# A change to a kernel

A Trainium2 kernel in raw Bass. Each change is traced through the code before it is run; then its result is given, and at the end why.

## The inputs

From the reference program:

~~~python
kernel_name = 'mk_conv_seq_d1_conv_nchw256_r4_8aa79f'
~~~

The reference program's inputs, by name, type and shape:

~~~text
x: float32 [16, 64, 16, 16]
L0_conv_norm1_g: float32 [64]
L0_conv_norm1_b: float32 [64]
L0_conv_in_w: float32 [192, 64]
L0_conv_in_b: float32 [192]
L0_conv_out_w: float32 [64, 64]
L0_conv_out_b: float32 [64]
L0_conv_proj_w: float32 [64, 64]
L0_conv_proj_b: float32 [64]
L0_conv_norm2_g: float32 [64]
L0_conv_norm2_b: float32 [64]
L0_conv_fc1_w: float32 [256, 64]
L0_conv_fc1_b: float32 [256]
L0_conv_fc2_w: float32 [64, 256]
L0_conv_fc2_b: float32 [64]
~~~

## The kernel

This version passes the check below. Parts that the changes do not touch are left out, as marked.

~~~python
from contextlib import ExitStack
import numpy as np
import concourse.bass as bass
from concourse import mybir
F32 = mybir.dt.float32
F32R = mybir.dt.float32r
ALU = mybir.AluOpType
ACT = mybir.ActivationFunctionType
AX = mybir.AxisListType
B, C, HH, WW = 16, 64, 16, 16
WIN, SHIFT = 8, 4
HEADS = 8
D = C // HEADS
HIDDEN = 4 * C
EPS = 1e-6
P = 128
TOK = HH * WW
TILES = B // 2
L = WIN * WIN
PAIRS = TOK // L
BLK = TOK // P
GRP = BLK * 2
M2 = HIDDEN // P
STEP = 2 * TOK
STEPS = TILES // 2
ALL = TILES * TOK
NV = 12
G1, B1, BQ, OUTB, PROJB, G2, B2, FC2B, FC1B = 0, 1, 2, 5, 6, 7, 8, 9, 10
NM = 12
EARLY = P + NM + NV + 3 * C
LATE = P + HIDDEN + M2 * C + 2 * P
def swin_block_kernel(nc, x_tok_d, x_ch_d, early_d, late_d, out_d):
    ctx = ExitStack()
    with ctx:
        def sb(name, shape, dtype=F32):
            return ctx.enter_context(nc.sbuf_tensor(name, shape, dtype))
        def bank(name):
            return ctx.enter_context(nc.psum_tensor(name, [P, 512], F32))
        def sem(name):
            return ctx.enter_context(nc.semaphore(name))
        x_tok = sb("x_tok", [P, ALL])
        x_ch = sb("x_ch", [P, ALL])
        early = sb("early", [P, EARLY])
        late = sb("late", [P, LATE])
        ident = early[:, 0:P]
        half_mask = early[:, P:P + 2]
        head_mask = early[:, P + 2:P + 2 + HEADS]
        row_mask = early[:, P + 10:P + 12]
        vec = early[:, P + NM:P + NM + NV]
        w_in_t = early[:, P + NM + NV:EARLY]
        perm_v = late[:, 0:P]
        w_fc1_t = late[:, P:P + HIDDEN]
# ... lines 53 to 56 left out
        b_qkv = sb("b_qkv", [P, 4])
        w_out = sb("w_out", [P, 2, C])
        b_out = sb("b_out", [P, 1])
        w_fc1 = sb("w_fc1", [P, 2, HIDDEN])
        b_fc1 = sb("b_fc1", [P, M2])
        stats1 = sb("stats1", [P, 2, GRP, 6])
        mv1 = sb("mv1", [P, 2, GRP, 2])
# ... lines 64 to 84 left out
        recip_x = sb("recip_x", [P, PAIRS * HEADS, 2 * D])
        recip_t = sb("recip_t", [P, 512])
        attn = sb("attn", [P, PAIRS, 2, L])
        y_tile = sb("y_tile", [P, 2, TOK])
        y_all = sb("y_all", [P, ALL])
        z_all = sb("z_all", [P, ALL])
        hidden = sb("hidden", [P, 2, 4, STEP])
        result = sb("result", [P, 2, STEP])
        ps_s = [bank("ps_s0"), bank("ps_s1")]
        ps_pt = bank("ps_pt")
        ps_u = [bank("ps_u0"), bank("ps_u1")]
        ps_m0, ps_m1, ps_m2 = bank("ps_m0"), bank("ps_m1"), bank("ps_m2")
        ps_h = [ps_s[0], ps_s[1], ps_pt, ps_m0]
        ps_f = ps_u
        s_early, s_late = sem("s_early"), sem("s_late")
        s_xtok, s_xch = [sem(f"s_xtok{i}") for i in range(4)], sem("s_xch")
        s_ident = sem("s_ident")
        s_zero, s_wqkv, s_bps, s_bias, s_lps, s_latew = (
            sem("s_zero"), sem("s_wqkv"), sem("s_bps"), sem("s_bias"), sem("s_lps"), sem("s_latew"))
# ... lines 104 to 107 left out
        s_scores, s_max, s_shifted, s_exp, s_sum, s_pt, s_ptsb, s_pv = (
            sem("s_scores"), sem("s_max"), sem("s_shifted"), sem("s_exp"), sem("s_sum"), sem("s_pt"),
            sem("s_ptsb"), sem("s_pv"))
        s_recip, s_recx, s_r, s_rsb, s_attn, s_proj, s_y, s_ycopy, s_yt = (
            sem("s_recip"), sem("s_recx"), sem("s_r"), sem("s_rsb"), sem("s_attn"), sem("s_proj"),
            sem("s_y"), sem("s_ycopy"), sem("s_yt"))
        s_st2, s_mv2, s_var2, s_rstd2, s_zhat, s_zt, s_z = (
            sem("s_st2"), sem("s_mv2"), sem("s_var2"), sem("s_rstd2"), sem("s_zhat"), sem("s_zt"), sem("s_z"))
        s_fc1, s_gelu, s_fc2, s_res = sem("s_fc1"), sem("s_gelu"), sem("s_fc2"), sem("s_res")
        s_out = [sem(f"s_out{s}") for s in range(STEPS)]
        XTOK = [(0, 1), (1, 2), (2, 4), (4, 8)]
        def xtok_load(k):
            return next(i for i, (a, b) in enumerate(XTOK) if a <= k < b)
        def tile_ok(k):
            return not isinstance(k, int) or 0 <= k < TILES
        def later(k, n):
            return not isinstance(k, int) or k >= n
        def all_tiles(eng, first, tile):
            for t in range(first, TILES):
                tile(t, t % 2)
        block = ctx.enter_context(nc.Block())
        @block.sync
        def _(sp):
            a, b = XTOK[0]
            sp.dma_start(x_tok[:, a * TOK:b * TOK], x_tok_d[:, a * TOK:b * TOK]).then_inc(s_xtok[0], 16)
            for i in range(1, 4):
                a, b = XTOK[i]
                sp.dma_start(x_tok[:, a * TOK:b * TOK], x_tok_d[:, a * TOK:b * TOK]).then_inc(s_xtok[i], 16)
            sp.dma_start(late[:], late_d).then_inc(s_late, 16)
            sp.dma_start(x_ch[:], x_ch_d).then_inc(s_xch, 16)
            for s in range(STEPS):
                sp.wait_ge(s_res, s + 1)
                sp.dma_start(out_d[:, s * STEP:(s + 1) * STEP], result[:, s % 2, :]).then_inc(s_out[s], 16)
            for s in range(STEPS):
                sp.wait_ge(s_out[s], 16)
        @block.tensor
        def _(pe):
            def scores(k, b, p):
                if p == 0:
                    pe.wait_ge(s_kmask, k + 1)
                    pe.wait_ge(s_qkch, 3 * k + 3)
                if later(k * PAIRS + p, 2):
                    pe.wait_ge(s_exp, k * PAIRS + p - 1)
                nc.tensor.matmul(ps_s[p % 2][:], q_bd[:, b, p, :],
                                 k_mask[:, b, p].rearrange("q h j -> q (h j)"),
                                 start=True, stop=True).then_inc(s_scores, 1)
            def shift_scores(k, b, p):
                if not later(k * PAIRS + p, 1):
                    pe.wait_ge(s_ident, 1)
                pe.wait_ge(s_max, k * PAIRS + p + 1)
                nc.tensor.matmul(ps_s[p % 2][:], minus_ident[:],
                                 row_max[:, p % 2, :].unsqueeze(2).to_broadcast([P, HEADS, L]),
                                 start=False, stop=True, skip_group_check=True).then_inc(s_shifted, 1)
            def transpose_probs(k, b, p):
                pe.wait_ge(s_exp, k * PAIRS + p + 1)
                if later(k * PAIRS + p, 1):
                    pe.wait_ge(s_ptsb, k * PAIRS + p)
                for hp in range(4):
                    ins = nc.tensor.transpose(ps_pt[:, hp * P:(hp + 1) * P],
                                              probs[:, p % 2, hp * P:(hp + 1) * P], ident)
                ins.then_inc(s_pt, 1)
            def weigh_values(k, b, p):
                pe.wait_ge(s_ptsb, k * PAIRS + p + 1)
                if p == 0:
                    pe.wait_ge(s_vz, 2 * k + 2)
                    if later(k, 2):
                        pe.wait_ge(s_attn, k - 1)
                for hp in range(4):
                    ins = nc.tensor.matmul(ps_u[b][32 * hp:32 * hp + 32, p * P:(p + 1) * P],
                                           v_z[:, b, p, 32 * hp:32 * hp + 32],
                                           probs_t[:, p % 2, hp * P:(hp + 1) * P],
                                           start=True, stop=True, tile_position=(0, 32 * hp))
                ins.then_inc(s_pv, 1)
            def x_transpose(k, b):
                pe.wait_ge(s_xhat, k + 1)
                if later(k, 1):
                    pe.wait_ge(s_vz, 2 * k)
                for n in range(BLK):
                    ins = nc.tensor.transpose(ps_m0[:, n * P:(n + 1) * P],
                                              xhat[:, b, n * P:(n + 1) * P], ident)
                ins.then_inc(s_x1, 1)
            def project_qk(k, b):
                pe.wait_ge(s_xn, k + 1)
                for i in range(2):
                    ins = nc.tensor.matmul(ps_m0[:, i * TOK:(i + 1) * TOK], w_qkv[:, i, :], xn[:, b, :],
                                           start=True, stop=True)
                ins.then_inc(s_qk, 1)
            def project_v(k, b):
                pe.wait_ge(s_qkch, 3 * k + 3)
                nc.tensor.matmul(ps_m0[:, 0:TOK], w_qkv[:, 2, :], xn[:, b, :],
                                 start=True, stop=True).then_inc(s_v, 1)
            def v_transpose(k, b):
                pe.wait_ge(s_vch, k + 1)
                if not later(k, 1):
                    pe.wait_ge(s_late, 16)
                for p in range(PAIRS):
                    ins = nc.tensor.transpose(ps_m0[:, p * P:(p + 1) * P],
                                              v_ch[:, p].rearrange("q u j -> q (u j)"), perm_v)
                ins.then_inc(s_vt, 1)
            def recip_transpose(k, b):
                pe.wait_ge(s_recx, k + 1)
                if later(k, 2):
                    pe.wait_ge(s_z, k - 1)
                for p in range(PAIRS):
                    ins = nc.tensor.transpose(
                        ps_m1[:, p * P:(p + 1) * P],
                        recip_x[:, p * HEADS:(p + 1) * HEADS, :].rearrange("q h e -> q (h e)"), ident)
                ins.then_inc(s_r, 1)
            def project_out(k, b):
                pe.wait_ge(s_attn, k + 1)
                if not later(k, 1):
                    pe.wait_ge(s_latew, 4)
                if later(k, 1):
                    pe.wait_ge(s_zhat, k)
                for w in range(2):
                    ins = nc.tensor.matmul(ps_m2[C * w:C * w + C, 0:TOK], w_out[:, w, :], attn[:, :, w, :],
                                           start=True, stop=True)
                ins.then_inc(s_proj, 1)
            def y_transpose(k, b):
                pe.wait_ge(s_y, k + 1)
                for n in range(BLK):
                    ins = nc.tensor.transpose(ps_m2[:, n * P:(n + 1) * P],
                                              y_tile[:, b, n * P:(n + 1) * P], ident)
                ins.then_inc(s_yt, 1)
            def z_transpose(k, b):
                pe.wait_ge(s_zhat, k + 1)
                pe.wait_ge(s_rsb, k + 1 + tile_ok(k + 1))
                for n in range(BLK):
                    ins = nc.tensor.transpose(ps_m1[:, n * P:(n + 1) * P],
                                              zhat[:, b, n * P:(n + 1) * P], ident)
                ins.then_inc(s_zt, 1)
            def fc1(s):
                pe.wait_ge(s_z, 2 * s + 2)
                for n in range(4):
                    w, m = n // M2, n % M2
                    if s >= 1:
                        pe.wait_ge(s_gelu, 4 * (s - 1) + n + 1)
                    nc.tensor.matmul(ps_h[n][:], w_fc1[:, w, m * P:(m + 1) * P],
                                     z_all[:, s * STEP:(s + 1) * STEP], start=True, stop=True).then_inc(s_fc1, 1)
            def fc2(s):
                if s >= 2:
                    pe.wait_ge(s_res, s - 1)
                for m in range(M2):
                    for w in range(2):
                        n = w * M2 + m
                        pe.wait_ge(s_gelu, 4 * s + n + 1)
                        ins = nc.tensor.matmul(ps_f[s % 2][C * w:C * w + C, :], w_fc2_t[:, m * C:(m + 1) * C],
                                               hidden[:, s % 2, n, :], start=(m == 0), stop=(m == M2 - 1))
                ins.then_inc(s_fc2, 1)
            def tile(t, b):
                last = isinstance(t, int) and t == TILES - 1
                for p in range(PAIRS):
                    nk, nb, np_ = (t, b, p + 1) if p + 1 < PAIRS else (t + 1, 1 - b, 0)
                    more = not (last and p == PAIRS - 1)
                    if more:
                        scores(nk, nb, np_)
                    transpose_probs(t, b, p)
                    if p >= 1:
                        weigh_values(t, b, p - 1)
                    elif tile_ok(t - 1):
                        weigh_values(t - 1, 1 - b, PAIRS - 1)
                    if p == 0:
                        if tile_ok(t + 1):
                            project_qk(t + 1, 1 - b)
                        if tile_ok(t - 1):
                            recip_transpose(t - 1, 1 - b)
                    if p == 1 and tile_ok(t + 1):
                        project_v(t + 1, 1 - b)
                    if p == 2:
                        if tile_ok(t + 1):
                            v_transpose(t + 1, 1 - b)
                        if tile_ok(t - 1):
                            project_out(t - 1, 1 - b)
                    if p == 3:
                        if tile_ok(t - 2):
                            z_transpose(t - 2, b)
                        if tile_ok(t + 2):
                            x_transpose(t + 2, b)
                        if tile_ok(t - 1):
                            y_transpose(t - 1, 1 - b)
                    if more:
                        shift_scores(nk, nb, np_)
# ... lines 290 to 304 left out
            for m in range(M2):
                ins = nc.tensor.matmul(ps_u[1][:, C + 1 + m:C + 2 + m], w_fc1_t[0:C, m * P:(m + 1) * P],
                                       vec[0:C, B2:B2 + 1], start=True, stop=True)
            ins.then_inc(s_lps, 1)
            v_transpose(0, 0)
            scores(0, 0, 0)
            shift_scores(0, 0, 0)
            x_transpose(1, 1)
            all_tiles(pe, 0, tile)
            weigh_values(TILES - 1, 1, PAIRS - 1)
            fc1(0)
            recip_transpose(TILES - 1, 1)
# ... lines 317 to 328 left out
        def _(dve):
            def bn_stats(k, b, groups, src, stats_b, s_st):
                for n in groups:
                    nc.vector.bn_stats(stats_b[:, b, n, :], src[:, n * C:(n + 1) * C]).then_inc(s_st, 1)
            def bn_aggr(k, b, stats_b, mv_b, s_st, s_mv):
                dve.wait_ge(s_st, GRP * k + GRP)
                for n in range(GRP):
                    ins = nc.vector.bn_aggr(mv_b[:, b, n, :], stats_b[:, b, n, :])
                ins.then_inc(s_mv, 1)
            def normalise(k, b, dst, src, mv_b, rstd_b, s_done):
                for n in range(GRP):
                    ins = nc.vector.tensor_scalar(dst[:, b, n * C:(n + 1) * C], src[:, n * C:(n + 1) * C],
                                                  mv_b[:, b, n, 0:1], rstd_b[:, b, n:n + 1],
                                                  op0=ALU.subtract, op1=ALU.mult)
                ins.then_inc(s_done, 1)
            def x_of(k):
                return x_tok[:, bass.ds(k * TOK, TOK)]
            def ln1_stats(k, b):
                if isinstance(k, int):
                    dve.wait_ge(s_xtok[xtok_load(k)], 16)
                bn_stats(k, b, range(GRP), x_of(k), stats1, s_st1)
            def ln1_aggr(k, b):
                if later(k, 2):
                    dve.wait_ge(s_rstd1, k - 1)
                bn_aggr(k, b, stats1, mv1, s_st1, s_mv1)
            def ln1_apply(k, b):
                dve.wait_ge(s_rstd1, k + 1)
                if later(k, 2):
                    dve.wait_ge(s_x1, k - 1)
                normalise(k, b, xhat, x_of(k), mv1, rstd1, s_xhat)
            def ln2_stats(k, b):
                dve.wait_ge(s_yt, k + 1)
                bn_stats(k, b, range(GRP), ps_m2[:, 0:TOK], stats2, s_st2)
                bn_aggr(k, b, stats2, mv2, s_st2, s_mv2)
            def ln2_apply(k, b):
                dve.wait_ge(s_rstd2, k + 1)
                normalise(k, b, zhat, ps_m2[:, 0:TOK], mv2, rstd2, s_zhat)
            def find_max(k, b, p):
                dve.wait_ge(s_scores, k * PAIRS + p + 1)
                if later(k * PAIRS + p, 2):
                    dve.wait_ge(s_shifted, k * PAIRS + p - 1)
                nc.vector.tensor_reduce(row_max[:, p % 2, :], ps_s[p % 2][:].rearrange("q (h j) -> q h j", h=HEADS),
                                        axis=AX.X, op=ALU.max).then_inc(s_max, 1)
            def sum_rows(k, b, p):
                dve.wait_ge(s_exp, k * PAIRS + p + 1)
                nc.vector.tensor_reduce(row_sum[:, b, p, :],
                                        probs[:, p % 2, :].rearrange("q (h j) -> q h j", h=HEADS),
                                        axis=AX.X, op=ALU.add).then_inc(s_sum, 1)
            def reciprocal(k, b):
                dve.wait_ge(s_sum, PAIRS * k + PAIRS)
                if later(k, 1):
                    dve.wait_ge(s_recx, k)
                nc.vector.reciprocal(recip[:], row_sum[:, b].rearrange("q p h -> q (p h)")).then_inc(s_recip, 1)
            def normalise_attn(k, b):
                dve.wait_ge(s_pv, PAIRS * k + PAIRS)
                dve.wait_ge(s_rsb, k + 1)
                if later(k, 1):
                    dve.wait_ge(s_proj, k)
                nc.vector.tensor_tensor(attn[:].rearrange("q p w i -> q (p w i)"), ps_u[b][:], recip_t[:],
                                        op=ALU.mult).then_inc(s_attn, 1)
            def residual(k, b):
                dve.wait_ge(s_proj, k + 1)
                if not later(k, 1):
                    dve.wait_ge(s_xch, 16)
                    dve.wait_ge(s_latew, 6)
                if later(k, 2):
                    dve.wait_ge(s_yt, k - 1)
                    dve.wait_ge(s_ycopy, k - 1)
                nc.vector.scalar_tensor_tensor(y_tile[:, b, :], ps_m2[:, 0:TOK], b_out[:, 0:1],
                                               x_ch[:, bass.ds(k * TOK, TOK)],
                                               op0=ALU.add, op1=ALU.add).then_inc(s_y, 1)
            def finish(s):
                dve.wait_ge(s_fc2, s + 1)
                dve.wait_ge(s_ycopy, 2 * s + 2)
                if s >= 2:
                    dve.wait_ge(s_out[s - 2], 16)
                nc.vector.scalar_tensor_tensor(result[:, s % 2, :], ps_f[s % 2][:], vec[:, FC2B:FC2B + 1],
                                               y_all[:, s * STEP:(s + 1) * STEP],
                                               op0=ALU.add, op1=ALU.add).then_inc(s_res, 1)
            def tile(t, b):
                last = isinstance(t, int) and t == TILES - 1
                for p in range(PAIRS):
                    if p + 1 < PAIRS:
                        find_max(t, b, p + 1)
                    elif not last:
                        find_max(t + 1, 1 - b, 0)
                    if p == 2 and tile_ok(t - 1):
                        normalise_attn(t - 1, 1 - b)
                    if p == 3 and tile_ok(t - 1):
                        residual(t - 1, 1 - b)
                    sum_rows(t, b, p)
                    if p == 0 and tile_ok(t - 2):
                        ln2_stats(t - 2, b)
                    if p == 1 and tile_ok(t - 2):
                        ln2_apply(t - 2, b)
                    if p == 2 and tile_ok(t + 2):
                        ln1_apply(t + 2, b)
                    if p == 3:
                        if tile_ok(t + 3):
                            ln1_stats(t + 3, 1 - b)
                        reciprocal(t, b)
                        if tile_ok(t + 3):
                            ln1_aggr(t + 3, 1 - b)
# ... lines 432 to 443 left out
            nc.vector.tensor_scalar(b_qkv[:, 3:4], b_qkv[:, 0:1], float(D) ** -0.5, None,
                                    op0=ALU.mult).then_inc(s_bias, 1)
            nc.vector.tensor_scalar(minus_ident[:], ident, -1.0, None, op0=ALU.mult).then_inc(s_ident, 1)
            ln1_stats(1, 1)
            ln1_aggr(1, 1)
            dve.wait_ge(s_late, 16)
            for w in range(2):
                nc.vector.tensor_scalar(w_fc1[:, w, :], w_fc1_t, vec[:, G2:G2 + 1], half_mask[:, w:w + 1],
                                        op0=ALU.mult, op1=ALU.mult).then_inc(s_latew, 1)
            ln1_apply(1, 1)
            dve.wait_ge(s_lps, 1)
            for w in range(2):
                nc.vector.tensor_scalar(w_out[:, w, :], ps_u[1][:, 0:C], row_mask[:, w:w + 1], None,
                                        op0=ALU.mult).then_inc(s_latew, 1)
            nc.vector.tensor_tensor(b_out[:], ps_u[1][:, C:C + 1], vec[:, PROJB:PROJB + 1],
                                    op=ALU.add).then_inc(s_latew, 1)
            nc.vector.tensor_tensor(b_fc1[:], ps_u[1][:, C + 1:C + 1 + M2], vec[:, FC1B:FC1B + M2],
                                    op=ALU.add).then_inc(s_latew, 1)
            find_max(0, 0, 0)
            ln1_stats(2, 0)
            ln1_aggr(2, 0)
            all_tiles(dve, 0, tile)
            ln2_stats(TILES - 2, 0)
            normalise_attn(TILES - 1, 1)
            ln2_apply(TILES - 2, 0)
            residual(TILES - 1, 1)
            finish(0)
            ln2_stats(TILES - 1, 1)
            ln2_apply(TILES - 1, 1)
            for s in range(1, STEPS):
                finish(s)
        @block.scalar
        def _(act):
            def evacuate_xn(k, b):
                act.wait_ge(s_x1, k + 1)
                if later(k, 2):
                    act.wait_ge(s_v, k - 1)
                nc.scalar.activation(xn[:, b, :], ps_m0[:, 0:TOK], ACT.Copy).then_inc(s_xn, 1)
            def evacuate_qk(k, b):
                act.wait_ge(s_qk, k + 1)
                if later(k, 2):
                    act.wait_ge(s_scores, PAIRS * k - PAIRS)
                for w in range(2):
                    r = slice(C * w, C * w + C)
                    nc.scalar.activation(q_bd[r, b, :, w * L:(w + 1) * L],
                                         ps_m0[r, 0:TOK].rearrange("q (p i) -> q p i", p=PAIRS),
                                         ACT.Identity, bias=b_qkv[r, 3:4], scale=float(D) ** -0.5).then_inc(s_qkch, 1)
                if later(k, 2):
                    act.wait_ge(s_kmask, k - 1)
                nc.scalar.activation(k_ch[:, b, :], ps_m0[:, TOK:2 * TOK], ACT.Identity,
                                     bias=b_qkv[:, 1:2]).then_inc(s_qkch, 1)
            def evacuate_v(k, b):
                act.wait_ge(s_v, k + 1)
                nc.scalar.activation(v_ch[:], ps_m0[:, 0:TOK].rearrange("q (p i) -> q p i", p=PAIRS)
                                     .unsqueeze(2).to_broadcast([P, PAIRS, 2, L]),
                                     ACT.Identity, bias=b_qkv[:, 2:3]).then_inc(s_vch, 1)
            def evacuate_vt(k, b):
                act.wait_ge(s_vt, k + 1)
                if later(k, 2):
                    act.wait_ge(s_pv, PAIRS * k - PAIRS)
                for u in range(2):
                    r = slice(L * u, L * u + L)
                    c = slice(2 * D * u, 2 * D * u + 2 * D)
                    nc.scalar.activation(
                        v_z[r, b].rearrange("q p (a e) -> q (p a) e", e=4 * D)[:, :, c],
                        ps_m0[r, :].rearrange("q (b e) -> q b e", e=4 * D)[:, :, c],
                        ACT.Copy).then_inc(s_vz, 1)
            def exponentiate(k, b, p):
                act.wait_ge(s_shifted, k * PAIRS + p + 1)
                if later(k * PAIRS + p, 2):
                    act.wait_ge(s_pt, k * PAIRS + p - 1)
                    act.wait_ge(s_sum, k * PAIRS + p - 1)
                nc.scalar.activation(probs[:, p % 2, :], ps_s[p % 2][:], ACT.Exp).then_inc(s_exp, 1)
            def evacuate_pt(k, b, p):
                act.wait_ge(s_pt, k * PAIRS + p + 1)
                if later(k * PAIRS + p, 2):
                    act.wait_ge(s_pv, k * PAIRS + p - 1)
                nc.scalar.activation(probs_t[:, p % 2, :], ps_pt[:], ACT.Copy).then_inc(s_ptsb, 1)
            def evacuate_r(k, b):
                act.wait_ge(s_r, k + 1)
                if later(k, 1):
                    act.wait_ge(s_attn, k)
                nc.scalar.activation(recip_t[:], ps_m1[:], ACT.Copy).then_inc(s_rsb, 1)
            def evacuate_z(k, b):
                act.wait_ge(s_zt, k + 1)
                nc.scalar.activation(z_all[:, bass.ds(k * TOK, TOK)], ps_m1[:, 0:TOK], ACT.Copy).then_inc(s_z, 1)
            def gelu(s):
                for n in range(4):
                    act.wait_ge(s_fc1, 4 * s + n + 1)
                    if s >= 2:
                        act.wait_ge(s_fc2, s - 1)
                    nc.scalar.activation(hidden[:, s % 2, n, :], ps_h[n][:], ACT.Gelu,
                                         bias=b_fc1[:, n % M2:n % M2 + 1]).then_inc(s_gelu, 1)
            def tile(t, b):
                last = isinstance(t, int) and t == TILES - 1
                for p in range(PAIRS):
                    evacuate_pt(t, b, p)
                    if p + 1 < PAIRS:
                        exponentiate(t, b, p + 1)
                    elif not last:
                        exponentiate(t + 1, 1 - b, 0)
                    if p == 0:
                        if tile_ok(t + 1):
                            evacuate_qk(t + 1, 1 - b)
                        if tile_ok(t - 1):
                            evacuate_r(t - 1, 1 - b)
                    if p == 1 and tile_ok(t + 1):
                        evacuate_v(t + 1, 1 - b)
                    if p == 2 and tile_ok(t + 1):
                        evacuate_vt(t + 1, 1 - b)
                    if p == 3:
                        if tile_ok(t - 2):
                            evacuate_z(t - 2, b)
                        if tile_ok(t + 2):
                            evacuate_xn(t + 2, b)
            act.dma_start(early[:], early_d).then_inc(s_early, 16)
            evacuate_xn(0, 0)
            act.wait_ge(s_bias, 2)
            act.wait_ge(s_zero, 3)
            evacuate_qk(0, 0)
            evacuate_v(0, 0)
            evacuate_vt(0, 0)
            exponentiate(0, 0, 0)
            evacuate_xn(1, 1)
            all_tiles(act, 0, tile)
            act.wait_ge(s_latew, 6)
            evacuate_r(TILES - 1, 1)
            gelu(0)
            evacuate_z(TILES - 2, 0)
# ... lines 573 to 577 left out
        def _(pool):
            def rstd(k, b, mv_b, var_b, rstd_b, s_mv, s_var, s_rstd):
                pool.wait_ge(s_mv, k + 1)
                nc.gpsimd.tensor_scalar(var_b[:, b, :], mv_b[:, b, :, 1], 1.0, EPS,
                                        op0=ALU.mult, op1=ALU.add).then_inc(s_var, 1)
                pool.wait_ge(s_var, k + 1)
                nc.gpsimd.tensor_tensor(rstd_b[:, b, :], var_b[:, b, :], minus_half[:],
                                        op=ALU.pow).then_inc(s_rstd, 1)
            def rstd_1(k, b):
                rstd(k, b, mv1, var1, rstd1, s_mv1, s_var1, s_rstd1)
            def rstd_2(k, b):
                rstd(k, b, mv2, var2, rstd2, s_mv2, s_var2, s_rstd2)
            def mask_k(k, b):
                pool.wait_ge(s_qkch, 3 * k + 3)
                if not later(k, 1):
                    pool.wait_ge(s_early, 16)
                if later(k, 2):
                    pool.wait_ge(s_scores, PAIRS * k - PAIRS)
                for h in range(HEADS):
                    ins = nc.gpsimd.tensor_scalar(k_mask[:, b, :, h, :],
                                                  k_ch[:, b, :].rearrange("q (p j) -> q p j", p=PAIRS),
                                                  head_mask[:, h:h + 1], 0.0, op0=ALU.mult, op1=ALU.add)
                ins.then_inc(s_kmask, 1)
            def expand_recip(k, b):
                pool.wait_ge(s_recip, k + 1)
                if later(k, 1):
                    pool.wait_ge(s_r, k)
                nc.gpsimd.tensor_scalar(recip_x[:], recip[:].unsqueeze(2).to_broadcast([P, PAIRS * HEADS, 2 * D]),
                                        1.0, 0.0, op0=ALU.mult, op1=ALU.add).then_inc(s_recx, 1)
            def copy_y(k, b):
                pool.wait_ge(s_y, k + 1)
                nc.gpsimd.tensor_scalar(y_all[:, bass.ds(k * TOK, TOK)], y_tile[:, b, :], 1.0, 0.0,
                                        op0=ALU.mult, op1=ALU.add).then_inc(s_ycopy, 1)
            def tile(t, b):
                if tile_ok(t - 1):
                    expand_recip(t - 1, 1 - b)
                if tile_ok(t + 2):
                    rstd_1(t + 2, b)
                if tile_ok(t - 2):
                    rstd_2(t - 2, b)
                if tile_ok(t + 1):
                    mask_k(t + 1, 1 - b)
                if tile_ok(t - 1):
                    copy_y(t - 1, 1 - b)
            nc.gpsimd.memset(minus_half[:], -0.5).then_inc(s_zero, 1)
            nc.gpsimd.memset(q_bd[:], 0.0).then_inc(s_zero, 1)
            nc.gpsimd.memset(v_z[:], 0.0).then_inc(s_zero, 1)
            pool.wait_ge(s_zero, 1)
            rstd_1(0, 0)
            rstd_1(1, 1)
            mask_k(0, 0)
            all_tiles(pool, 0, tile)
            rstd_2(TILES - 2, 0)
            expand_recip(TILES - 1, 1)
            copy_y(TILES - 1, 1)
            rstd_2(TILES - 1, 1)
def kernel(**inputs):
    import concourse.bacc as bacc
# ... lines 636 to 639 left out
    x_ch = xr.transpose(0, 2, 1, 3, 5, 4, 6).reshape(P, ALL)
    x_tok = xr.transpose(5, 4, 6, 1, 3, 0, 2).reshape(P, ALL)
    q = np.arange(P)
    ident = np.eye(P, dtype=f)
# ... lines 644 to 648 left out
    def twice(v):
        return np.concatenate([v, v], 0)
# ... lines 651 to 662 left out
    for name, v in (("x_tok_d", x_tok), ("x_ch_d", x_ch), ("early_d", early), ("late_d", late)):
        arrays[name] = np.ascontiguousarray(v)
        args.append(nc.dram_tensor(name, v.shape, mybir.dt.from_np(v.dtype), kind="ExternalInput").ap())
    args.append(nc.dram_tensor("out_d", (P, ALL), F32, kind="ExternalOutput").ap())
# ... lines 667 to 672 left out
~~~

## The check

Each version is built for the chip and then run in the instruction-level simulator with its race detector on. The run must end, and the outputs must be finite and agree with the reference within bounds. A version can fail by a data race, a semaphore race, a deadlock, NaN or inf, wrong values, a read of memory that it has not written, or a refusal by the build. The simulator fills memory that was never written with NaN and refuses most reads of bytes that still belong to an earlier tile. The race detector takes semaphore waits and drains, with what follows from them, as order. Queue order serves between TensorE's matmuls and transposes, except in the row-tile case below; on another engine it does not order a compute instruction's write after an earlier compute instruction's read, whatever the distance. It also counts as data races, when nothing orders them, two engines on one PSUM bank and 32-partition quadrant, reads included; two matmuls from different row tiles of one tiling mode into one bank and quadrant; and two Pool instructions in which different Q7 cores both read or both write the same 16 partitions, the cores being counted from each operand's start partition. A wait on an engine's compute instruction covers its earlier compute instructions. Most reads of SBUF or PSUM bytes last written under another tensor's name are refused, padding included.

## Change 1, to the kernel above

~~~diff
--- before.py
+++ after.py
@@ -57,7 +57,8 @@
         b_qkv = sb("b_qkv", [P, 4])
         w_out = sb("w_out", [P, 2, C])
         b_out = sb("b_out", [P, 1])
-        w_fc1 = sb("w_fc1", [P, 2, HIDDEN])
+        w_fc1 = sb("w_fc1", [P, HIDDEN])
+        w_fc1_r = sb("w_fc1_r", [P, 2, HIDDEN], F32R)
         b_fc1 = sb("b_fc1", [P, M2])
         stats1 = sb("stats1", [P, 2, GRP, 6])
         mv1 = sb("mv1", [P, 2, GRP, 2])
@@ -85,9 +86,8 @@
         recip_x = sb("recip_x", [P, PAIRS * HEADS, 2 * D])
         recip_t = sb("recip_t", [P, 512])
         attn = sb("attn", [P, PAIRS, 2, L])
-        y_tile = sb("y_tile", [P, 2, TOK])
         y_all = sb("y_all", [P, ALL])
-        z_all = sb("z_all", [P, ALL])
+        z_all = sb("z_all", [P, 2, ALL], F32R)
         hidden = sb("hidden", [P, 2, 4, STEP])
         result = sb("result", [P, 2, STEP])
         ps_s = [bank("ps_s0"), bank("ps_s1")]
@@ -108,23 +108,19 @@
         s_scores, s_max, s_shifted, s_exp, s_sum, s_pt, s_ptsb, s_pv = (
             sem("s_scores"), sem("s_max"), sem("s_shifted"), sem("s_exp"), sem("s_sum"), sem("s_pt"),
             sem("s_ptsb"), sem("s_pv"))
-        s_recip, s_recx, s_r, s_rsb, s_attn, s_proj, s_y, s_ycopy, s_yt = (
+        s_recip, s_recx, s_r, s_rsb, s_attn, s_proj, s_y, s_yt = (
             sem("s_recip"), sem("s_recx"), sem("s_r"), sem("s_rsb"), sem("s_attn"), sem("s_proj"),
-            sem("s_y"), sem("s_ycopy"), sem("s_yt"))
-        s_st2, s_mv2, s_var2, s_rstd2, s_zhat, s_zt, s_z = (
-            sem("s_st2"), sem("s_mv2"), sem("s_var2"), sem("s_rstd2"), sem("s_zhat"), sem("s_zt"), sem("s_z"))
+            sem("s_y"), sem("s_yt"))
+        s_st2, s_mv2, s_var2, s_rstd2, s_zhat, s_zt, s_z, s_zlow = (
+            sem("s_st2"), sem("s_mv2"), sem("s_var2"), sem("s_rstd2"), sem("s_zhat"), sem("s_zt"), sem("s_z"),
+            sem("s_zlow"))
         s_fc1, s_gelu, s_fc2, s_res = sem("s_fc1"), sem("s_gelu"), sem("s_fc2"), sem("s_res")
         s_out = [sem(f"s_out{s}") for s in range(STEPS)]
         XTOK = [(0, 1), (1, 2), (2, 4), (4, 8)]
         def xtok_load(k):
             return next(i for i, (a, b) in enumerate(XTOK) if a <= k < b)
         def tile_ok(k):
-            return not isinstance(k, int) or 0 <= k < TILES
-        def later(k, n):
-            return not isinstance(k, int) or k >= n
-        def all_tiles(eng, first, tile):
-            for t in range(first, TILES):
-                tile(t, t % 2)
+            return 0 <= k < TILES
         block = ctx.enter_context(nc.Block())
         @block.sync
         def _(sp):
@@ -146,13 +142,13 @@
                 if p == 0:
                     pe.wait_ge(s_kmask, k + 1)
                     pe.wait_ge(s_qkch, 3 * k + 3)
-                if later(k * PAIRS + p, 2):
+                if k * PAIRS + p >= 2:
                     pe.wait_ge(s_exp, k * PAIRS + p - 1)
                 nc.tensor.matmul(ps_s[p % 2][:], q_bd[:, b, p, :],
                                  k_mask[:, b, p].rearrange("q h j -> q (h j)"),
                                  start=True, stop=True).then_inc(s_scores, 1)
             def shift_scores(k, b, p):
-                if not later(k * PAIRS + p, 1):
+                if k * PAIRS + p == 0:
                     pe.wait_ge(s_ident, 1)
                 pe.wait_ge(s_max, k * PAIRS + p + 1)
                 nc.tensor.matmul(ps_s[p % 2][:], minus_ident[:],
@@ -160,7 +156,7 @@
                                  start=False, stop=True, skip_group_check=True).then_inc(s_shifted, 1)
             def transpose_probs(k, b, p):
                 pe.wait_ge(s_exp, k * PAIRS + p + 1)
-                if later(k * PAIRS + p, 1):
+                if k * PAIRS + p >= 1:
                     pe.wait_ge(s_ptsb, k * PAIRS + p)
                 for hp in range(4):
                     ins = nc.tensor.transpose(ps_pt[:, hp * P:(hp + 1) * P],
@@ -170,7 +166,7 @@
                 pe.wait_ge(s_ptsb, k * PAIRS + p + 1)
                 if p == 0:
                     pe.wait_ge(s_vz, 2 * k + 2)
-                    if later(k, 2):
+                    if k >= 2:
                         pe.wait_ge(s_attn, k - 1)
                 for hp in range(4):
                     ins = nc.tensor.matmul(ps_u[b][32 * hp:32 * hp + 32, p * P:(p + 1) * P],
@@ -180,7 +176,7 @@
                 ins.then_inc(s_pv, 1)
             def x_transpose(k, b):
                 pe.wait_ge(s_xhat, k + 1)
-                if later(k, 1):
+                if k >= 1:
                     pe.wait_ge(s_vz, 2 * k)
                 for n in range(BLK):
                     ins = nc.tensor.transpose(ps_m0[:, n * P:(n + 1) * P],
@@ -198,7 +194,7 @@
                                  start=True, stop=True).then_inc(s_v, 1)
             def v_transpose(k, b):
                 pe.wait_ge(s_vch, k + 1)
-                if not later(k, 1):
+                if k == 0:
                     pe.wait_ge(s_late, 16)
                 for p in range(PAIRS):
                     ins = nc.tensor.transpose(ps_m0[:, p * P:(p + 1) * P],
@@ -206,8 +202,8 @@
                 ins.then_inc(s_vt, 1)
             def recip_transpose(k, b):
                 pe.wait_ge(s_recx, k + 1)
-                if later(k, 2):
-                    pe.wait_ge(s_z, k - 1)
+                if k >= 2:
+                    pe.wait_ge(s_zlow, 2 * k - 2)
                 for p in range(PAIRS):
                     ins = nc.tensor.transpose(
                         ps_m1[:, p * P:(p + 1) * P],
@@ -215,9 +211,9 @@
                 ins.then_inc(s_r, 1)
             def project_out(k, b):
                 pe.wait_ge(s_attn, k + 1)
-                if not later(k, 1):
-                    pe.wait_ge(s_latew, 4)
-                if later(k, 1):
+                if k == 0:
+                    pe.wait_ge(s_latew, 3)
+                if k >= 1:
                     pe.wait_ge(s_zhat, k)
                 for w in range(2):
                     ins = nc.tensor.matmul(ps_m2[C * w:C * w + C, 0:TOK], w_out[:, w, :], attn[:, :, w, :],
@@ -227,7 +223,7 @@
                 pe.wait_ge(s_y, k + 1)
                 for n in range(BLK):
                     ins = nc.tensor.transpose(ps_m2[:, n * P:(n + 1) * P],
-                                              y_tile[:, b, n * P:(n + 1) * P], ident)
+                                              y_all[:, k * TOK + n * P:k * TOK + (n + 1) * P], ident)
                 ins.then_inc(s_yt, 1)
             def z_transpose(k, b):
                 pe.wait_ge(s_zhat, k + 1)
@@ -237,13 +233,18 @@
                                               zhat[:, b, n * P:(n + 1) * P], ident)
                 ins.then_inc(s_zt, 1)
             def fc1(s):
-                pe.wait_ge(s_z, 2 * s + 2)
+                pe.wait_ge(s_zlow, 4 * s + 4)
+                if s == 0:
+                    pe.wait_ge(s_latew, 7)
                 for n in range(4):
                     w, m = n // M2, n % M2
                     if s >= 1:
                         pe.wait_ge(s_gelu, 4 * (s - 1) + n + 1)
-                    nc.tensor.matmul(ps_h[n][:], w_fc1[:, w, m * P:(m + 1) * P],
-                                     z_all[:, s * STEP:(s + 1) * STEP], start=True, stop=True).then_inc(s_fc1, 1)
+                    for part in range(2):
+                        ins = nc.tensor.matmul(ps_h[n][:], w_fc1_r[:, part, m * P:(m + 1) * P],
+                                               z_all[:, w, s * STEP:(s + 1) * STEP],
+                                               start=(part == 0), stop=(part == 1))
+                    ins.then_inc(s_fc1, 1)
             def fc2(s):
                 if s >= 2:
                     pe.wait_ge(s_res, s - 1)
@@ -255,7 +256,7 @@
                                                hidden[:, s % 2, n, :], start=(m == 0), stop=(m == M2 - 1))
                 ins.then_inc(s_fc2, 1)
             def tile(t, b):
-                last = isinstance(t, int) and t == TILES - 1
+                last = t == TILES - 1
                 for p in range(PAIRS):
                     nk, nb, np_ = (t, b, p + 1) if p + 1 < PAIRS else (t + 1, 1 - b, 0)
                     more = not (last and p == PAIRS - 1)
@@ -310,7 +311,8 @@
             scores(0, 0, 0)
             shift_scores(0, 0, 0)
             x_transpose(1, 1)
-            all_tiles(pe, 0, tile)
+            for t in range(TILES):
+                tile(t, t % 2)
             weigh_values(TILES - 1, 1, PAIRS - 1)
             fc1(0)
             recip_transpose(TILES - 1, 1)
@@ -342,18 +344,17 @@
                                                   op0=ALU.subtract, op1=ALU.mult)
                 ins.then_inc(s_done, 1)
             def x_of(k):
-                return x_tok[:, bass.ds(k * TOK, TOK)]
+                return x_tok[:, k * TOK:(k + 1) * TOK]
             def ln1_stats(k, b):
-                if isinstance(k, int):
-                    dve.wait_ge(s_xtok[xtok_load(k)], 16)
+                dve.wait_ge(s_xtok[xtok_load(k)], 16)
                 bn_stats(k, b, range(GRP), x_of(k), stats1, s_st1)
             def ln1_aggr(k, b):
-                if later(k, 2):
+                if k >= 2:
                     dve.wait_ge(s_rstd1, k - 1)
                 bn_aggr(k, b, stats1, mv1, s_st1, s_mv1)
             def ln1_apply(k, b):
                 dve.wait_ge(s_rstd1, k + 1)
-                if later(k, 2):
+                if k >= 2:
                     dve.wait_ge(s_x1, k - 1)
                 normalise(k, b, xhat, x_of(k), mv1, rstd1, s_xhat)
             def ln2_stats(k, b):
@@ -363,9 +364,15 @@
             def ln2_apply(k, b):
                 dve.wait_ge(s_rstd2, k + 1)
                 normalise(k, b, zhat, ps_m2[:, 0:TOK], mv2, rstd2, s_zhat)
+            def z_low(k, b):
+                for w in range(2):
+                    dve.wait_ge(s_z, 2 * k + w + 1)
+                    nc.vector.tensor_tensor(z_all[C:P, w, k * TOK:(k + 1) * TOK], ps_m1[w * C:(w + 1) * C, 0:TOK],
+                                            z_all[0:C, w, k * TOK:(k + 1) * TOK],
+                                            op=ALU.subtract).then_inc(s_zlow, 1)
             def find_max(k, b, p):
                 dve.wait_ge(s_scores, k * PAIRS + p + 1)
-                if later(k * PAIRS + p, 2):
+                if k * PAIRS + p >= 2:
                     dve.wait_ge(s_shifted, k * PAIRS + p - 1)
                 nc.vector.tensor_reduce(row_max[:, p % 2, :], ps_s[p % 2][:].rearrange("q (h j) -> q h j", h=HEADS),
                                         axis=AX.X, op=ALU.max).then_inc(s_max, 1)
@@ -376,37 +383,34 @@
                                         axis=AX.X, op=ALU.add).then_inc(s_sum, 1)
             def reciprocal(k, b):
                 dve.wait_ge(s_sum, PAIRS * k + PAIRS)
-                if later(k, 1):
+                if k >= 1:
                     dve.wait_ge(s_recx, k)
                 nc.vector.reciprocal(recip[:], row_sum[:, b].rearrange("q p h -> q (p h)")).then_inc(s_recip, 1)
             def normalise_attn(k, b):
                 dve.wait_ge(s_pv, PAIRS * k + PAIRS)
                 dve.wait_ge(s_rsb, k + 1)
-                if later(k, 1):
+                if k >= 1:
                     dve.wait_ge(s_proj, k)
                 nc.vector.tensor_tensor(attn[:].rearrange("q p w i -> q (p w i)"), ps_u[b][:], recip_t[:],
                                         op=ALU.mult).then_inc(s_attn, 1)
             def residual(k, b):
                 dve.wait_ge(s_proj, k + 1)
-                if not later(k, 1):
+                if k == 0:
                     dve.wait_ge(s_xch, 16)
-                    dve.wait_ge(s_latew, 6)
-                if later(k, 2):
-                    dve.wait_ge(s_yt, k - 1)
-                    dve.wait_ge(s_ycopy, k - 1)
-                nc.vector.scalar_tensor_tensor(y_tile[:, b, :], ps_m2[:, 0:TOK], b_out[:, 0:1],
-                                               x_ch[:, bass.ds(k * TOK, TOK)],
+                    dve.wait_ge(s_latew, 5)
+                nc.vector.scalar_tensor_tensor(y_all[:, k * TOK:(k + 1) * TOK], ps_m2[:, 0:TOK], b_out[:, 0:1],
+                                               x_ch[:, k * TOK:(k + 1) * TOK],
                                                op0=ALU.add, op1=ALU.add).then_inc(s_y, 1)
             def finish(s):
                 dve.wait_ge(s_fc2, s + 1)
-                dve.wait_ge(s_ycopy, 2 * s + 2)
+                dve.wait_ge(s_y, 2 * s + 2)
                 if s >= 2:
                     dve.wait_ge(s_out[s - 2], 16)
                 nc.vector.scalar_tensor_tensor(result[:, s % 2, :], ps_f[s % 2][:], vec[:, FC2B:FC2B + 1],
                                                y_all[:, s * STEP:(s + 1) * STEP],
                                                op0=ALU.add, op1=ALU.add).then_inc(s_res, 1)
             def tile(t, b):
-                last = isinstance(t, int) and t == TILES - 1
+                last = t == TILES - 1
                 for p in range(PAIRS):
                     if p + 1 < PAIRS:
                         find_max(t, b, p + 1)
@@ -421,6 +425,8 @@
                         ln2_stats(t - 2, b)
                     if p == 1 and tile_ok(t - 2):
                         ln2_apply(t - 2, b)
+                    if p == 0 and tile_ok(t - 3):
+                        z_low(t - 3, 1 - b)
                     if p == 2 and tile_ok(t + 2):
                         ln1_apply(t + 2, b)
                     if p == 3:
@@ -447,9 +453,7 @@
             ln1_stats(1, 1)
             ln1_aggr(1, 1)
             dve.wait_ge(s_late, 16)
-            for w in range(2):
-                nc.vector.tensor_scalar(w_fc1[:, w, :], w_fc1_t, vec[:, G2:G2 + 1], half_mask[:, w:w + 1],
-                                        op0=ALU.mult, op1=ALU.mult).then_inc(s_latew, 1)
+            nc.vector.tensor_scalar(w_fc1[:], w_fc1_t, vec[:, G2:G2 + 1], None, op0=ALU.mult).then_inc(s_latew, 1)
             ln1_apply(1, 1)
             dve.wait_ge(s_lps, 1)
             for w in range(2):
@@ -460,35 +464,42 @@
             nc.vector.tensor_tensor(b_fc1[:], ps_u[1][:, C + 1:C + 1 + M2], vec[:, FC1B:FC1B + M2],
                                     op=ALU.add).then_inc(s_latew, 1)
             find_max(0, 0, 0)
+            nc.vector.tensor_copy(w_fc1_r[:, 0, :], w_fc1[:]).then_inc(s_latew, 1)
+            dve.wait_ge(s_latew, 6)
+            nc.vector.tensor_tensor(w_fc1_r[:, 1, :], w_fc1[:], w_fc1_r[:, 0, :], op=ALU.subtract).then_inc(s_latew, 1)
             ln1_stats(2, 0)
             ln1_aggr(2, 0)
-            all_tiles(dve, 0, tile)
+            for t in range(TILES):
+                tile(t, t % 2)
             ln2_stats(TILES - 2, 0)
+            z_low(TILES - 3, 1)
             normalise_attn(TILES - 1, 1)
             ln2_apply(TILES - 2, 0)
             residual(TILES - 1, 1)
+            z_low(TILES - 2, 0)
             finish(0)
             ln2_stats(TILES - 1, 1)
             ln2_apply(TILES - 1, 1)
+            z_low(TILES - 1, 1)
             for s in range(1, STEPS):
                 finish(s)
         @block.scalar
         def _(act):
             def evacuate_xn(k, b):
                 act.wait_ge(s_x1, k + 1)
-                if later(k, 2):
+                if k >= 2:
                     act.wait_ge(s_v, k - 1)
                 nc.scalar.activation(xn[:, b, :], ps_m0[:, 0:TOK], ACT.Copy).then_inc(s_xn, 1)
             def evacuate_qk(k, b):
                 act.wait_ge(s_qk, k + 1)
-                if later(k, 2):
+                if k >= 2:
                     act.wait_ge(s_scores, PAIRS * k - PAIRS)
                 for w in range(2):
                     r = slice(C * w, C * w + C)
                     nc.scalar.activation(q_bd[r, b, :, w * L:(w + 1) * L],
                                          ps_m0[r, 0:TOK].rearrange("q (p i) -> q p i", p=PAIRS),
                                          ACT.Identity, bias=b_qkv[r, 3:4], scale=float(D) ** -0.5).then_inc(s_qkch, 1)
-                if later(k, 2):
+                if k >= 2:
                     act.wait_ge(s_kmask, k - 1)
                 nc.scalar.activation(k_ch[:, b, :], ps_m0[:, TOK:2 * TOK], ACT.Identity,
                                      bias=b_qkv[:, 1:2]).then_inc(s_qkch, 1)
@@ -499,7 +510,7 @@
                                      ACT.Identity, bias=b_qkv[:, 2:3]).then_inc(s_vch, 1)
             def evacuate_vt(k, b):
                 act.wait_ge(s_vt, k + 1)
-                if later(k, 2):
+                if k >= 2:
                     act.wait_ge(s_pv, PAIRS * k - PAIRS)
                 for u in range(2):
                     r = slice(L * u, L * u + L)
@@ -510,23 +521,25 @@
                         ACT.Copy).then_inc(s_vz, 1)
             def exponentiate(k, b, p):
                 act.wait_ge(s_shifted, k * PAIRS + p + 1)
-                if later(k * PAIRS + p, 2):
+                if k * PAIRS + p >= 2:
                     act.wait_ge(s_pt, k * PAIRS + p - 1)
                     act.wait_ge(s_sum, k * PAIRS + p - 1)
                 nc.scalar.activation(probs[:, p % 2, :], ps_s[p % 2][:], ACT.Exp).then_inc(s_exp, 1)
             def evacuate_pt(k, b, p):
                 act.wait_ge(s_pt, k * PAIRS + p + 1)
-                if later(k * PAIRS + p, 2):
+                if k * PAIRS + p >= 2:
                     act.wait_ge(s_pv, k * PAIRS + p - 1)
                 nc.scalar.activation(probs_t[:, p % 2, :], ps_pt[:], ACT.Copy).then_inc(s_ptsb, 1)
             def evacuate_r(k, b):
                 act.wait_ge(s_r, k + 1)
-                if later(k, 1):
+                if k >= 1:
                     act.wait_ge(s_attn, k)
                 nc.scalar.activation(recip_t[:], ps_m1[:], ACT.Copy).then_inc(s_rsb, 1)
             def evacuate_z(k, b):
                 act.wait_ge(s_zt, k + 1)
-                nc.scalar.activation(z_all[:, bass.ds(k * TOK, TOK)], ps_m1[:, 0:TOK], ACT.Copy).then_inc(s_z, 1)
+                for w in range(2):
+                    nc.scalar.activation(z_all[0:C, w, k * TOK:(k + 1) * TOK], ps_m1[w * C:(w + 1) * C, 0:TOK],
+                                         ACT.Copy).then_inc(s_z, 1)
             def gelu(s):
                 for n in range(4):
                     act.wait_ge(s_fc1, 4 * s + n + 1)
@@ -535,7 +548,7 @@
                     nc.scalar.activation(hidden[:, s % 2, n, :], ps_h[n][:], ACT.Gelu,
                                          bias=b_fc1[:, n % M2:n % M2 + 1]).then_inc(s_gelu, 1)
             def tile(t, b):
-                last = isinstance(t, int) and t == TILES - 1
+                last = t == TILES - 1
                 for p in range(PAIRS):
                     evacuate_pt(t, b, p)
                     if p + 1 < PAIRS:
@@ -565,8 +578,9 @@
             evacuate_vt(0, 0)
             exponentiate(0, 0, 0)
             evacuate_xn(1, 1)
-            all_tiles(act, 0, tile)
-            act.wait_ge(s_latew, 6)
+            for t in range(TILES):
+                tile(t, t % 2)
+            act.wait_ge(s_latew, 5)
             evacuate_r(TILES - 1, 1)
             gelu(0)
             evacuate_z(TILES - 2, 0)
@@ -589,9 +603,9 @@
                 rstd(k, b, mv2, var2, rstd2, s_mv2, s_var2, s_rstd2)
             def mask_k(k, b):
                 pool.wait_ge(s_qkch, 3 * k + 3)
-                if not later(k, 1):
+                if k == 0:
                     pool.wait_ge(s_early, 16)
-                if later(k, 2):
+                if k >= 2:
                     pool.wait_ge(s_scores, PAIRS * k - PAIRS)
                 for h in range(HEADS):
                     ins = nc.gpsimd.tensor_scalar(k_mask[:, b, :, h, :],
@@ -600,14 +614,10 @@
                 ins.then_inc(s_kmask, 1)
             def expand_recip(k, b):
                 pool.wait_ge(s_recip, k + 1)
-                if later(k, 1):
+                if k >= 1:
                     pool.wait_ge(s_r, k)
                 nc.gpsimd.tensor_scalar(recip_x[:], recip[:].unsqueeze(2).to_broadcast([P, PAIRS * HEADS, 2 * D]),
                                         1.0, 0.0, op0=ALU.mult, op1=ALU.add).then_inc(s_recx, 1)
-            def copy_y(k, b):
-                pool.wait_ge(s_y, k + 1)
-                nc.gpsimd.tensor_scalar(y_all[:, bass.ds(k * TOK, TOK)], y_tile[:, b, :], 1.0, 0.0,
-                                        op0=ALU.mult, op1=ALU.add).then_inc(s_ycopy, 1)
             def tile(t, b):
                 if tile_ok(t - 1):
                     expand_recip(t - 1, 1 - b)
@@ -617,8 +627,6 @@
                     rstd_2(t - 2, b)
                 if tile_ok(t + 1):
                     mask_k(t + 1, 1 - b)
-                if tile_ok(t - 1):
-                    copy_y(t - 1, 1 - b)
             nc.gpsimd.memset(minus_half[:], -0.5).then_inc(s_zero, 1)
             nc.gpsimd.memset(q_bd[:], 0.0).then_inc(s_zero, 1)
             nc.gpsimd.memset(v_z[:], 0.0).then_inc(s_zero, 1)
@@ -626,10 +634,10 @@
             rstd_1(0, 0)
             rstd_1(1, 1)
             mask_k(0, 0)
-            all_tiles(pool, 0, tile)
+            for t in range(TILES):
+                tile(t, t % 2)
             rstd_2(TILES - 2, 0)
             expand_recip(TILES - 1, 1)
-            copy_y(TILES - 1, 1)
             rstd_2(TILES - 1, 1)
 def kernel(**inputs):
     import concourse.bacc as bacc
~~~

### Trace

1. The diff in order.
 - Buffers: `w_fc1` becomes `[P, HIDDEN]`; `w_fc1_r` (F32R) is new; `y_tile` goes; `z_all` becomes `[P, 2, ALL]` F32R.
 - Semaphores: `s_ycopy` goes and `s_zlow` is new.
 - `later`, `all_tiles` and `bass.ds` become plain integer tests and slices, on every engine.
 - PE: `recip_transpose` waits `s_zlow`; `project_out` waits `s_latew` 3; `y_transpose` reads `y_all`; `fc1` waits `s_zlow` and `s_latew` 7 and issues two matmuls per bank.
 - DVE: new `z_low` reads `ps_m1`; `residual` writes `y_all`; `finish` waits `s_y`; the weight preparation is rewritten.
 - ACT: `evacuate_z` is two activations, so `s_z` gains 2 per tile; the tail wait becomes `s_latew` 5.
 - Pool: `copy_y` goes.

2. Integer tests. Every k is an int in the old unrolled loops, so `not later(k, 1)` equals `k == 0` for the indices used. Same instructions result.

3. Arithmetic of fc1. Old weights were `w_fc1_t` times `half_mask`, both halves of the partitions being used, so `w_fc1_t` carries the weights in both. Now rows 0:64 of `z_all[:, w]` hold the rounded z of half w, and rows 64:128 hold z minus that. The parts of `w_fc1_r` are rounded w and w minus rounded w. Summing K over 128 rows and over two parts gives (z_hi + z_lo)(w_hi + w_lo). `start=(part == 0)` clears the bank once, part 1 accumulates, and `s_fc1` rises after part 1, so `gelu` counts 4s+n+1 stay right. No value is lost beyond rounding.

4. Operand legality. `z_low` has one PSUM input (partition 0 or 64), one SBUF input at 0 and an output at 64. The Trainium skill on VectorE and PSUM allows one PSUM tensor input and warns only of two SBUF inputs in different quadrants; here there is one SBUF input. Output is SBUF. `evacuate_z` with w=1 reads PSUM 64:128 and writes SBUF 0:64, both quadrant starts. fc1 operands are both F32R, written by instructions whose output is F32R; the output is 512 fp32, one bank.

5. `s_latew` counts on DVE: w_fc1 1, w_out 2 and 3, b_out 4, b_fc1 5, `w_fc1_r` part 0 6, part 1 7. `project_out` needs w_out: 3. `residual` needs b_out: 5 covers it. ACT needs b_fc1: 5. `fc1(0)` waits 7. All agree.

6. Does `tensor_copy(w_fc1_r[:, 0, :], w_fc1[:])` read w_fc1 safely? The write is `s_latew` 1, and DVE does not wait on it before the copy. Between them stand four normalise instructions, two w_out, b_out, b_fc1 and `find_max`, nine DVE instructions, with waits on `s_rstd1`, `s_lps` and `s_scores`; the printed producers of these do not depend on w_fc1, and part of PE's preamble is left out. The Trainium skill on VectorE measured stale reads only for consecutive operations, and says one intervening DVE operation removes it. The stated queue-order exclusion is a write after an earlier read; this is a read after a distant write. Some risk remains. The adjacent pair, part 0 then part 1, does have `dve.wait_ge(s_latew, 6)`, which covers w_fc1 too.

7. `ps_m1` reuse. `z_low` w=0 waits `s_z` 2k+1 and reads partitions 0:64 while ACT may read 64:128. Does that collide? Quadrants 0 and 1 against 2 and 3 of one bank: the Trainium skill on PSUM says different quadrants run clean. w=1 waits 2k+2, after ACT has finished both.
 - Next writer: `recip_transpose(k)` follows z(k-2) and waits `s_zlow` 2k-2, exactly tiles 0..k-2. k=2 needs 2, k=7 needs 12.
 - `z_transpose(k)` waits `s_rsb`, so ACT has left the bank.
 - z(7) after z(6): `s_zhat` 8 comes from `ln2_apply(7)`, which follows `z_low(6)` on DVE, and `z_low(6)` itself waited `s_z` 14. Any left-out PE wait on `s_z` is not needed for this.

8. Deadlock at t=3. PE in p=0 issues scores(3,1), transpose_probs(3,0), weigh(2,3), qk(4), then `recip_transpose(2)` waits `s_zlow` 2. DVE reaches `z_low(0)` after find_max(3,1) (scores issued), sum_rows(3,0) (exp(3,0) needs shift in tile 2) and ln2_stats(1) (y_transpose(1), PE tile 2, p=3). `s_z` 2 comes from ACT tile 2, p=3. shift_scores(3,1) comes later and is not needed by these. The cycle does not close. t=7 is the same with z_low(4).

9. Tail. `z_low(5)` needs z_transpose(5) and evacuate_z(5), both in tile 7; it then frees recip_transpose(7) at 12. `fc1(0)` needs `s_zlow` 4, given in tile 4. `z_low(6)` needs evacuate_z(6), after gelu(0), which needs only fc1(0), ahead on PE. Some PE and ACT tail lines are left out. finish(0) now waits behind z_low(6): only fc2(2) needs `s_res` 1, and gelu work behind evacuate_z(6) already forces z_transpose(6) before fc2(1). finish(1) waits behind z_low(7): fc2(3) needs it, yet fc2(3) follows fc1(3), which needs z(7) anyway. No circle.

10. Removal of y_tile and copy_y. Each `y_all` column range is written once, so no buffer is reused and the removed `s_yt`/`s_ycopy` waits guarded only y_tile. `y_transpose` waits `s_y` k+1; `finish` waits `s_y` 2s+2 for DVE's own writes. Did other reuse lean on those waits? `row_sum[b]` over reciprocal(k-2): reciprocal(k-1) waits `s_recx` k-1, whose Pool source waited `s_recip`. `zhat[b]` over z_transpose(k-2): `s_yt` k+1 follows z_transpose(k-1) on PE. `mv2[b]` over normalise(k-2): the same `s_yt` wait follows PE's wait on `s_zhat` k. `var2`: `s_mv2` follows DVE's wait on `s_rstd2`. `mv1[b]` over apply(k-2): find_max's scores descend from x_transpose, which waits `s_xhat`. All hold.

11. `ps_u[1]` holds the bias results read up to b_fc1. First reuse is weigh_values(1,1,0), behind shift_scores waits on `s_max`, which follow b_fc1 on DVE. Ordered.

12. Weighing. No count, index or cycle fails. The riskiest new access on a shared bank is `z_low` on `ps_m1`, closed by `pe.wait_ge(s_zlow, 2 * k - 2)` and, at the end, by `s_zhat` 8. The remaining doubt is the distant unwaited DVE read of w_fc1 in step 6, which would be a data race if distance did not serve. The forecast is a pass.

Verdict before the run: it passes the check (chance of passing: 71 in 100).

### Result

The version failed with a data race.

~~~text
RaceCondition: Single-core race (core 0)
READ(w_fc1) without proper synchronization with prior op WRITE(w_fc1) which is DVE instruction #26, but this READ is only synchronized with DVE instructions through #25.
Prior Instruction I-959 : DVE TensorScalarPtr wait:S[s_late]>=16 out=[dt.float32@w_fc1_set:[[256, 128], [1, 256]]] in=[dt.float32@late_set+128:[[768, 128], [1, 256]], dt.float32@early_set+147:[[344, 128], [1, 1]]] op0=AluOpType.mult reverse0=False op1=AluOpType.bypass reverse1=False apply_transpose=False is_tensor_scalar_addr=False is_scalar_tensor_tensor=False is_tensor_tensor_scan=False negate_second_output=False  update:S[s_latew]++1
Current Instruction I-972 : DVE TensorCopy out=[dt.float32r@w_fc1_r_set:[[512, 128], [1, 256]]] in=[dt.float32@w_fc1_set:[[256, 128], [1, 256]]]  update:S[s_latew]++1
~~~

## Trying a fix

Step 6 named this access and excused it by distance. I-959 writes `w_fc1` as DVE instruction #26; the `tensor_copy`, I-972, is ordered only through #25. A repair must supply a DVE wait on `s_latew` before that copy; count 5 includes I-959's increment.

~~~diff
--- before.py
+++ after.py
@@ -465,4 +465,5 @@
                                     op=ALU.add).then_inc(s_latew, 1)
             find_max(0, 0, 0)
+            dve.wait_ge(s_latew, 5)
             nc.vector.tensor_copy(w_fc1_r[:, 0, :], w_fc1[:]).then_inc(s_latew, 1)
             dve.wait_ge(s_latew, 6)
~~~

The five earlier increments, for `w_fc1`, both halves of `w_out`, `b_out` and `b_fc1`, all stand before the wait on DVE, so it ends and orders the copy after I-959. No count moves: the copy still brings 6 and the subtraction 7. The remaining risk is a second fault that the stop at the copy hid, in `z_low`, the F32R products or the left-out tail lines; the printed waits there appear to hold. Chance of passing: 85 in 100.

The patched version passed the check.

The run confirms that `dve.wait_ge(s_latew, 5)` cures the fault; the patched version was not run on a chip. The cause's "must supply a DVE wait on `s_latew`" is too narrow: `dve.wait_ge(s_max, 1)` there, on `find_max`'s increment, would also cover the write. Count 1 names the write itself; 5 also makes the copy wait for `w_out`, `b_out` and `b_fc1`. The forecast's doubt about left-out tail lines did not come true.

## Why change 1 failed

The check decides: waits and drains count as order, and queue order serves only between TensorE instructions. A VectorE read of a VectorE write therefore needs one that covers the write. Before the change TensorE alone, in `fc1`, read `w_fc1` in the printed lines, after `pe.wait_ge(s_latew, 4)` in `project_out`.

On a chip, nine VectorE instructions separate the pair. The Trainium skill on VectorE reports that one intervening VectorE operation removed the stale read, so only the checker likely objects (not run).

The trace in hindsight. Step 6 found the exact pair and then let it go. It took the sentence about "a write after an earlier read" as the whole limit on queue order, although the same check grants queue order only between TensorE instructions.

The step also used a measured chip result to judge a checker question. Its count of nine intervening instructions is right but orders nothing for the detector. Following `s_rstd1` back to `ln1_aggr(1, 1)`, which is printed before the `w_fc1` write with only a wait on `s_late` between, would have shown that wait's coverage stopping one instruction short. The change's own `dve.wait_ge(s_latew, 6)` showed the form needed, one line too late for the copy; the patched version puts a wait of that form before it.

Step 12 carried the same error by ranking this as remaining doubt behind a pass. Step 5's `s_latew` values are right, but it checked only the waits present, not the copy that had none. Step 9 is wrong that only `fc2(2)` needs `s_res` 1: `sp.wait_ge(s_res, s + 1)` waits for it too, which closes no circle.

To carry over. When a change makes an engine other than TensorE read a buffer that the same engine wrote earlier, find the wait or drain before the read that covers that write. Neither the number of instructions between nor a wait that covers only instructions before the write satisfies this race detector.
